# A change to a kernel

A Trainium2 kernel in raw Bass. Each change is traced through the code before it is run; then its result is given, and at the end why.

## The inputs

From the reference program:

~~~python
kernel_name = 'mk_adj_preln_d1_adj_r2_5e1ae0'
~~~

The reference program's inputs, by name, type and shape:

~~~text
x: float32 [32, 256, 512]
adj: float32 [32, 256, 256]
L0_gnn_n2e_q_w: float32 [512, 512]
L0_gnn_n2e_q_b: float32 [512]
L0_gnn_n2e_k_w: float32 [512, 512]
L0_gnn_n2e_k_b: float32 [512]
L0_gnn_n2e_v_w: float32 [512, 512]
L0_gnn_n2e_v_b: float32 [512]
L0_gnn_e2n_q_w: float32 [512, 512]
L0_gnn_e2n_q_b: float32 [512]
L0_gnn_e2n_k_w: float32 [512, 512]
L0_gnn_e2n_k_b: float32 [512]
L0_gnn_e2n_v_w: float32 [512, 512]
L0_gnn_e2n_v_b: float32 [512]
L0_gnn_norm1_g: float32 [512]
L0_gnn_norm1_b: float32 [512]
L0_gnn_norm2_g: float32 [512]
L0_gnn_norm2_b: float32 [512]
L0_gnn_norm3_g: float32 [512]
L0_gnn_norm3_b: float32 [512]
L0_gnn_ffn_w1: float32 [2048, 512]
L0_gnn_ffn_b1: float32 [2048]
L0_gnn_ffn_w2: float32 [512, 2048]
L0_gnn_ffn_b2: float32 [512]
~~~

## The kernel

This version passes the check below. Parts that the changes do not touch are left out, as marked.

~~~python
from contextlib import ExitStack
import concourse.bass as bass
from concourse import mybir
F32 = mybir.dt.float32
F32R = mybir.dt.float32r
BF16 = mybir.dt.bfloat16
ALU = mybir.AluOpType
ACT = mybir.ActivationFunctionType
AX_X = mybir.AxisListType.X
P = 128
B, N, D, H = 32, 256, 512, 8
HD = D // H
FF = 4 * D
DC = D // P
NT = N // P
PAIRS = H // 2
# ... lines 17 to 20 left out
SCALE = HD ** -0.5
# ... lines 22 to 27 left out
QUAD = 4
QUADS = H // QUAD
# ... lines 30 to 46 left out
class FeedWeights:
# ... lines 48 to 60 left out
    def place(self, i):
# ... lines 62 to 70 left out
    def source(self, m):
# ... lines 72 to 75 left out
        first = (n - DC) * 4 * P + (m % 2) * 2 * P
        return self.w2_dram[first:first + 2 * P, :].rearrange("(f p) d -> p f d", p=P)
# ... lines 78 to 87 left out
class Half:
    def __init__(self, att, batch, par, pos, before=None, side=None, ahead=True, turn=None):
        self.att, self.batch, self.par, self.pos = att, batch, par, pos
        self.before, self.side, self.ahead, self.turn = before, side, ahead, turn
        self.head0 = pos * H
        self.slot = slot_of(att, batch)
        self.is_first = att == 1 and isinstance(batch, int) and batch == 0
        self.is_second = att == 1 and isinstance(batch, int) and batch == 1
        self.is_last = att == 2 and self.slot == 1
        self.own_turn = self.is_first or (att == 2 and batch == 0)
        self.is_before_last = att == 2 and batch == B - 2
        self.is_last_edges = att == 1 and batch == B - 1
        self.pieces = END_PIECES if self.is_before_last else LAST_PIECES if self.is_last else SIDE_PIECES
        self.splits = END_SPLITS if self.is_before_last else LAST_SPLITS if self.is_last else SIDE_SPLITS
class Side:
    def __init__(self, att, batch, par):
        self.att, self.batch, self.par = att, batch, par
        self.slot = slot_of(att, batch)
        if att == 1:
            self.index = max(2 * batch - 1, 0)
        else:
            self.index = 2 * B - 1 if batch == B - 1 else 2 * batch + 2
        self.first = (GROUPS - 2) * self.index - 2
        self.by_pe = self.index < 4 or self.index == 2 * B - 1
        self.turned = 2 * min(self.index, 4) if self.by_pe else 2 * (self.index - 4)
        self.late = self.index == 2 * B - 1
    def projection(self, j):
        if self.att == 1:
            return "qk"[j % 2], 2 * ((j - 2) // 2)
        return "qk"[j // 4], 2 * (j % 2)
def first_half(k, par, before=True, side=True, ahead=True):
    return Half(1, k, par, 2 * k - 1,
                before=Half(2, k - 2, par, 2 * k - 2) if before else None,
                side=Side(2, k - 1, 1 - par) if side else None, ahead=ahead,
                turn=Side(1, k + 1, 1 - par) if k + 1 < B else None)
def second_half(k, par, side=True, ahead=True):
    return Half(2, k, par, 2 * k + 2,
                before=Half(1, k + 1, 1 - par, 2 * k + 1),
                side=Side(1, k + 2, par) if side else None, ahead=ahead,
                turn=Side(2, k + 1, 1 - par) if k + 2 < B else None)
def last_half(end):
    return Half(2, B - 1, 1, 2 * B - 1, before=end, ahead=False)
def at_least(engine, semaphore, value):
    if isinstance(value, int) and value <= 0:
        return
    engine.wait_ge(semaphore, value)
class Rows:
    def __init__(self, nc, ctx):
        def sb(name, shape, dt=F32):
            return ctx.enter_context(nc.sbuf_tensor(name, shape, dt))
        def sem(name):
            return ctx.enter_context(nc.semaphore(name))
        start = nc.sbuf_base
        place = (nc.sbuf_base + 31) // 32 * 32
        self.z1 = sb("z1", [P, RT, D])
        assert nc.sbuf_base == place + 4 * RT * D
        self.rows = {1: nc.alloc_sbuf_tensor_at("rows1", [P, PAIRS, NT * P], F32, offset=place)}
        self.pe_again = nc.alloc_sbuf_tensor_at("pe_again", [P, NT, D], F32, offset=place + 4 * NT * D)
        place = (nc.sbuf_base + 31) // 32 * 32
        self.z_blocks = sb("z_blocks", [P, DC, ROWS])
        assert nc.sbuf_base == place + 4 * DC * ROWS
        self.blocks = nc.alloc_sbuf_tensor_at("blocks", [P, DC, N], F32, offset=place)
        self.turned = nc.alloc_sbuf_tensor_at("turned", [P, 2, N], F32, offset=place + 4 * DC * N)
        self.adj_raw = nc.alloc_sbuf_tensor_at("adj_raw", [P, NT, N], F32, offset=place + 4 * (DC + 2) * N)
        place = (nc.sbuf_base + 31) // 32 * 32
        self.z_t = sb("z_t", [P, DC, ROWS])
        assert nc.sbuf_base == place + 4 * DC * ROWS
        self.pe = [nc.alloc_sbuf_tensor_at(f"pe{i}", [P, NT, D], F32, offset=place + i * 4 * NT * D) for i in range(2)]
        place = (nc.sbuf_base + 31) // 32 * 32
        self.z_t_hi, self.z_t_lo = sb("z_t_hi", [P, DC, ROWS], F32R), sb("z_t_lo", [P, DC, ROWS], F32R)
# ... lines 158 to 165 stand in the diff
        self.row_var, self.row_rstd = sb("row_var", [P, NT]), sb("row_rstd", [P, NT])
        self.gain2_c, self.bias2_c, self.b1_c = sb("gain2_c", [P, DC]), sb("bias2_c", [P, DC]), sb("b1_c", [P, FT])
        sb("between", [P, (nc.sbuf_base - start) % ROW_STEP and (ROW_STEP - (nc.sbuf_base - start) % ROW_STEP) // 4])
        self.heads_ps = [ctx.enter_context(nc.psum_tensor(f"heads_ps{i}", [P, 512], F32)) for i in range(2)]
        self.s_pv = sem("values_weighted")
        self.s_heads_part = sem("heads_part_ready")
        self.s_heads_t = sem("heads_t_ready")
        self.s_rows_ps = sem("rows_transposed")
        self.s_rows = sem("rows_ready")
        self.s_inv = sem("inv_sums_ready")
        self.s_biased = sem("residual_biased")
        self.s_res = sem("residual_added")
        self.s_row_stats = sem("row_stats_ready")
        self.s_row_var = sem("row_var_ready")
        self.s_row_rstd = sem("row_rstd_ready")
        self.s_ln = sem("rows_normalised")
        self.s_node = sem("node_stored")
        self.s_z_blocks = sem("z_blocks_loaded")
        self.s_z_turned = sem("z_turned")
        self.s_z_raw = sem("z_t_ready")
        self.s_z_hi = sem("z_t_hi_ready")
        self.s_z_lo = sem("z_t_lo_ready")
        self.s_passed = {"sp": sem("rows_passed_sp"), "dve": sem("rows_passed_dve")}
    def heads_across(self, act, h, p):
        pair = h.pos * PAIRS + p
        act.wait_ge(self.s_pv, h.head0 + 2 * p + 2)
        at_least(act, self.s_heads_t, pair)
        for a in range(2):
            own, other = slice(a * HD, (a + 1) * HD), slice((1 - a) * HD, (2 - a) * HD)
            last = act.activation(self.heads_part[own, :], self.heads_ps[p % 2][other, a * N:(a + 1) * N], ACT.Copy)
        last.then_inc(self.s_heads_part, 1)
    def heads_sum(self, dve, h, p):
        pair = h.pos * PAIRS + p
        dve.wait_ge(self.s_heads_part, pair + 1)
        at_least(dve, self.s_rows_ps, pair - 1)
        for a in range(2):
            own = slice(a * HD, (a + 1) * HD)
            last = dve.tensor_tensor(self.heads_t[p % 2][own, :], self.heads_ps[p % 2][own, a * N:(a + 1) * N],
                                     self.heads_part[own, :], ALU.add)
        last.then_inc(self.s_heads_t, 1)
    def transpose_heads(self, pe_eng, h, p):
        pair = h.pos * PAIRS + p
# ... lines 208 to 214 stand in the diff
        dve.wait_ge(self.s_inv, h.pos * QUADS + p // 2 + 1)
        dve.wait_ge(self.s_rows_ps, pair + 1)
        dve.tensor_tensor(self.rows[h.slot][:, p, :].rearrange("p (t a d) -> p t a d", t=NT, a=2),
                          self.heads_ps[p % 2][:, 0:NT * P].rearrange("p (t a d) -> p t a d", t=NT, a=2),
                          self.inv_sums[:, :, 2 * p:2 * p + 2].unsqueeze(3).to_broadcast([P, NT, 2, HD]), ALU.mult)\
            .then_inc(self.s_rows, 1)
    def residual(self, pool, h, src):
        pool.wait_ge(self.s_rows, (h.pos + 1) * PAIRS)
        for t in range(NT):
            r = self.rows[h.slot][:, :, t * P:(t + 1) * P]
            pool.wait_ge(self.s_biased, NT * h.pos + t + 1)
            add = pool.tensor_tensor(r, r, src[:, t, :].rearrange("p (c n) -> p c n", c=PAIRS), ALU.add)
        add.then_inc(self.s_res, 1)
    def row_moments(self, dve, h):
        dve.wait_ge(self.s_res, h.pos + 1)
        for t in range(NT):
            dve.bn_stats(self.row_stats[:, t, :], self.rows[h.slot][:, :, t * P:(t + 1) * P]).then_inc(self.s_row_stats, 1)
        for t in range(NT):
            dve.wait_ge(self.s_row_stats, h.pos * 2 * NT + t + 1)
            hold(dve, self.s_passed["dve"])
            dve.bn_aggr(self.row_mv[:, t, :], self.row_stats[:, t, :]).then_inc(self.s_row_stats, 1)
        dve.wait_ge(self.s_row_stats, (h.pos + 1) * 2 * NT)
        dve.tensor_scalar(self.row_var[:, :], self.row_mv[:, :, 1], LN_EPS, None, ALU.add).then_inc(self.s_row_var, 1)
    def row_power(self, pool, h):
        pool.wait_ge(self.s_row_var, h.pos + 1)
        pool.tensor_tensor(self.row_rstd[:, :], self.row_var[:, :], self.neg_half[:, :], ALU.pow)\
            .then_inc(self.s_row_rstd, 1)
    def normalise(self, pool, h):
        pool.wait_ge(self.s_row_rstd, h.pos + 1)
        for t in range(NT):
            r = self.rows[h.slot][:, :, t * P:(t + 1) * P]
            last = pool.tensor_scalar(r, r, self.row_mv[:, t, 0:1], self.row_rstd[:, t:t + 1], ALU.subtract, ALU.mult)
        last.then_inc(self.s_ln, 1)
    def z_turn(self, dve, r, c):
        if c == 0:
            dve.wait_ge(self.s_z_blocks, (r + 1) * 16 * (P // BLOCK))
        dve.transpose(self.z_t[:, c, :], self.z_blocks[:, c, :]).then_inc(self.s_z_turned, 1)
    def z_raw(self, act, r, c):
        act.wait_ge(self.s_z_turned, r * DC + c + 1)
        act.activation(self.z_t[:, c, :], self.z_t[:, c, :], ACT.Identity, bias=self.bias2_c[:, c:c + 1],
                       scale=self.gain2_c[:, c:c + 1]).then_inc(self.s_z_raw, 1)
    def z_split(self, engine, r, c):
        engine.wait_ge(self.s_z_raw, r * DC + c + 1)
        engine.tensor_copy(self.z_t_hi[:, c, :], self.z_t[:, c, :]).then_inc(self.s_z_hi, 1)
        engine.wait_ge(self.s_z_hi, r * DC + c + 1)
        engine.tensor_tensor(self.z_t_lo[:, c, :], self.z_t[:, c, :], self.z_t_hi[:, c, :].bitcast(F32), ALU.subtract)\
            .then_inc(self.s_z_lo, 1)
    def store_node(self, sp, half, node_rows):
        sp.wait_ge(self.s_ln, half.pos + 1)
        hold(sp, self.s_passed["sp"])
        for t in range(NT):
            sp.dma_start(node_rows[bass.ds(half.batch * N + t * P, P), :].rearrange("p (c n) -> p c n", c=PAIRS),
                         self.rows[half.slot][:, :, t * P:(t + 1) * P]).then_inc(self.s_node, 16)
        sp.wait_ge(self.s_node, (half.batch + 1) * 16 * NT)
        hold(sp, self.s_passed["sp"])
def attention_part(nc, x, adj, adj_t, w, columns, bv1_row, bv2_row, peeled_rows, node_rows, ff_columns, feed, late):
    with ExitStack() as ctx:
        def sb(name, shape, dt=F32):
            return ctx.enter_context(nc.sbuf_tensor(name, shape, dt))
        def ps(name):
            return ctx.enter_context(nc.psum_tensor(name, [P, 512], F32))
        def sem(name):
            return ctx.enter_context(nc.semaphore(name))
        taken = [0]
        def place(chunks, width):
            start = taken[0]
            taken[0] += chunks * width
            return feed.words(start, chunks * width).rearrange("p (c n) -> p c n", c=chunks)
        w_hi, w_lo = {}, {}
        for n in WEIGHTS:
            w_hi[n], w_lo[n] = place(DC, D), place(DC, D)
        q_hi = {1: sb("q1_hi", [P, PAIRS, N], F32R), 2: late.qk[0]}
        q_lo = {1: sb("q1_lo", [P, PAIRS, N], F32R), 2: late.qk[1]}
        k_hi = {1: sb("k1_hi", [P, PAIRS, N], F32R), 2: late.qk[2]}
        k_lo = {1: sb("k1_lo", [P, PAIRS, N], F32R), 2: late.qk[3]}
        pe_t_hi, pe_t_lo = [], []
        for i in range(2):
            pe_t_hi.append(place(DC, N))
            pe_t_lo.append(place(DC, N))
        edge_t_hi, edge_t_lo = place(DC, N), place(DC, N)
        v_both = {1: sb("v1", [P, NT, H, P], F32R),
                  2: place(NT, H * P).rearrange("p t (h n) -> p t h n", h=H)}
        pe = late.pe
        pe_again, blocks, turned, adj_raw = late.pe_again, late.blocks, late.turned, late.adj_raw
        mask = {a: sb(f"mask{a}", [P, NT, N], BF16) for a in (1, 2)}
# ... lines 300 to 305 stand in the diff
        rows, heads_ps, inv_sums, ident, neg_half = late.rows, late.heads_ps, late.inv_sums, late.ident, late.neg_half
        bv_row = {a: sb(f"bv{a}_row", [P, D]) for a in (1, 2)}
        col = {n: sb(f"{n}_col", [P, DC]) for n in COLUMN_VECTORS}
        neg_max = sb("neg_max", [P, QUAD, NT])
        sums = {a: sb(f"sums{a}", [P, NT, H]) for a in (1, 2)}
        x_stats, x_mv = sb("x_stats", [P, NT, BN_S]), sb("x_mv", [P, NT, BN_A])
        x_var, x_rstd, x_shift = (sb(n, [P, NT]) for n in ("x_var", "x_rstd", "x_shift"))
        bias_parts = sb("bias_parts", [P, 2 * DC])
        quad_ps = [ps(f"quad_ps{i}") for i in range(QUAD)]
        proj_ps = [ps(f"proj_ps{i}") for i in range(2)]
        feed_stage = [pe[0][:, :, :].rearrange("p t d -> p (t d)"), blocks[:, :, :].rearrange("p c n -> p (c n)")]
        s_columns = sem("columns_loaded")
        s_bv = sem("value_biases_loaded")
        s_stage = [sem(f"weights_staged{i}") for i in range(2)]
        s_w_hi = sem("weights_hi")
        s_w_lo = sem("weights_lo")
        s_w_scaled = sem("weights_scaled")
        s_w_bias = sem("weight_bias_products")
        s_b_bcast = sem("bias_broadcast")
        s_consts = sem("constants_ready")
        s_biases = sem("biases_ready")
        s_x = sem("x_loaded")
        s_x_stats = sem("x_stats_ready")
        s_x_var = sem("x_var_ready")
        s_x_rstd = sem("x_rstd_ready")
        s_x_shift = sem("x_shift_ready")
        s_pe = sem("pe_ready")
        s_pe_stored = sem("pe_stored")
        s_pe_again = sem("pe_again_loaded")
        s_adj = sem("adj_loaded")
        s_mask = sem("mask_ready")
        s_turn_ps = sem("turned_by_pe")
        s_t_hi, s_t_lo = sem("turned_by_pe_hi"), sem("turned_by_pe_lo")
        s_edge_stored = sem("edge_stored")
        s_blocks = sem("blocks_loaded")
        s_turned = sem("blocks_turned")
        s_b_hi, s_b_lo = sem("turned_blocks_hi"), sem("turned_blocks_lo")
        s_group = sem("proj_group_done")
        s_hi = sem("proj_hi_ready")
        s_lo = sem("proj_lo_ready")
        s_scores = sem("scores_done")
        s_max = sem("max_ready")
        s_exp = sem("exp_ready")
        s_probs_t = sem("probs_transposed")
        s_pt_hi = sem("probs_t_hi_ready")
        s_pt_lo = sem("probs_t_lo_ready")
        s_pv, s_rows, s_inv, s_biased = late.s_pv, late.s_rows, late.s_inv, late.s_biased
        s_res, s_ln = late.s_res, late.s_ln
        s_ff_columns = sem("ff_columns_loaded")
        s_passed = {e: sem(f"passed_{e}") for e in ("sp", "pool", "dve")}
        edge_rows = nc.dram_tensor("edge_rows", [N, D], F32).ap()
        HALVES = 2 * len(WEIGHTS)
        CH = DC // 2
        stage = [rows[a][:, :, :].rearrange("p (c a) n -> p c (a n)", c=CH) for a in (1, 2)]
        def v_parts(slot, t, lo):
            quarters = v_both[slot][:, t, :, :].rearrange("p h n -> p (h n)").rearrange("p (c x d) -> p c x d", x=4, d=HD)
            return quarters[:, :, 1:3, :] if lo else quarters[:, :, 0::3, :]
        def mask_number(att, batch):
            if att == 1:
                return 0 if isinstance(batch, int) and batch == 0 else 2 * batch - 1
            if isinstance(batch, int) and batch == B - 1:
                return 2 * B - 1
            return 2 * batch + 2
        def schedule(do_setup, do_project, do_half, do_drain):
            do_setup()
            start = Half(1, 0, 0, 0, side=Side(1, 1, 1), ahead=False)
            do_half(start)
            do_half(Half(1, 1, 1, 1, before=start, ahead=False))
            do_project(Side(2, 0, 0))
            for k in range(B - 2):
                do_half(second_half(k, k % 2, ahead=k + 3 < B))
                do_half(first_half(k + 2, k % 2, ahead=k + 3 < B))
            end = second_half(B - 2, 0, side=False, ahead=False)
            end.side = Side(2, B - 1, 1)
            do_half(end)
            do_project(end.side)
            last = last_half(end)
            last.side = end.side
            do_half(last)
            do_drain(last)
        block = ctx.enter_context(nc.Block())
        @block.sync
        def _(sp):
            def load_x(batch, par):
                hold(sp, s_passed["sp"])
                sp.dma_start(pe[par][:, :, :], x[bass.ds(batch * N, N), :].rearrange(
                    "(t p) d -> p t d", p=P)).then_inc(s_x, 16)
            def load_adj(att, batch):
                src = adj_t if att == 1 else adj
                hold(sp, s_passed["sp"])
                sp.dma_start(adj_raw[:, :, :], src[bass.ds(batch * N, N), :].rearrange(
                    "(t p) n -> p t n", p=P)).then_inc(s_adj, 16)
            def store_pe(batch, par):
                sp.wait_ge(s_pe, batch + 1)
                hold(sp, s_passed["sp"])
                sp.dma_start(peeled_rows[bass.ds(batch * N, N), :].rearrange(
                    "(t p) d -> p t d", p=P), pe[par][:, :, :]).then_inc(s_pe_stored, 16)
            def load_blocks(side):
                if side.att == 1:
                    sp.wait_ge(s_pe_stored, (side.batch + 1) * 16)
                    src = peeled_rows[side.batch * N:(side.batch + 1) * N, :]
                else:
                    sp.wait_ge(s_edge_stored, side.batch * 16 * NT)
                    src = edge_rows[:, :]
                hold(sp, s_passed["sp"])
                at_least(sp, s_b_lo, side.turned)
                hold(sp, s_passed["sp"])
                for b in range(P // BLOCK):
                    sp.dma_start(blocks[b * BLOCK:(b + 1) * BLOCK, :, :].rearrange("j c (a i) -> j c a i", i=BLOCK),
                                 src.rearrange("(a j) (c n) -> j c a n", j=BLOCK, c=DC)
                                 [:, :, :, b * BLOCK:(b + 1) * BLOCK]).then_inc(s_blocks, 16)
            def store_edge(half):
                sp.wait_ge(s_ln, half.pos + 1)
                hold(sp, s_passed["sp"])
                for t in range(NT):
                    sp.dma_start(edge_rows[t * P:(t + 1) * P, :].rearrange("p (c n) -> p c n", c=PAIRS),
                                 rows[half.slot][:, :, t * P:(t + 1) * P]).then_inc(s_edge_stored, 16)
            def load_feed(*halves):
                for i in halves:
                    at = feed.place(i)[0]
# ... lines 426 to 457 left out
            def half(h):
                if h.att == 2:
# ... lines 460 to 471 left out
                    if h.ahead:
                        sp.wait_ge(s_res, h.before.pos + 1)
# ... lines 474 to 528 left out
        def _(pool):
            def build_mask(att, batch, head0):
                number = mask_number(att, batch)
                pool.wait_ge(s_adj, (number + 1) * 16)
                at_least(pool, s_max, head0)
# ... lines 534 to 536 left out
            def setup():
                pool.memset(ident[:, :], 0.0).then_inc(s_consts, 1)
                pool.wait_ge(s_consts, 1)
                pool.affine_select(out=ident[:, :], in_=ident[:, :], compare_op=ALU.not_equal, fill=1.0,
# ... lines 541 to 549 left out
            def bias_ahead(h):
                if h.att == 2:
                    pool.wait_ge(s_pe_again, (h.batch + 1) * 16)
                else:
                    pool.wait_ge(s_pe_stored, max(h.batch + 1, 2) * 16)
                    pool.wait_ge(s_max, h.head0 + 1)
# ... lines 556 to 558 left out
            def split_turned(side):
                hi, lo = (pe_t_hi[side.par], pe_t_lo[side.par]) if side.att == 1 else (edge_t_hi, edge_t_lo)
                if side.att == 1:
                    pool.wait_ge(s_group, Side(2, side.batch - 2, side.par).first + 4)
                else:
                    pool.wait_ge(s_group, Side(2, side.batch - 1, side.par).first + GROUPS)
                for j in range(2):
                    raw = blocks[:, 0:2, :] if j else turned[:, :, :]
                    s = (slice(None), slice(2 * j, 2 * j + 2), slice(None))
# ... lines 568 to 574 left out
            def half(h):
                if h.is_first:
                    build_mask(1, 1, 0)
                elif h.is_second:
                    build_mask(2, 0, h.head0)
                elif h.is_before_last:
                    build_mask(2, B - 1, H * (2 * B - 2))
                elif h.side is not None and not h.is_last:
                    if h.att == 2:
                        build_mask(1, h.batch + 2, h.head0)
                    else:
                        build_mask(2, h.batch - 1, h.head0)
# ... lines 587 to 604 left out
        def _(pe_eng):
            mm, tr = pe_eng.matmul, pe_eng.transpose
            def three(out, stat_hi, stat_lo, mov_hi, mov_lo, first, last):
                mm(out, stat_hi, mov_hi, start=first, stop=False)
                mm(out, stat_hi, mov_lo, start=False, stop=False)
                return mm(out, stat_lo, mov_hi, start=False, stop=last)
            def side_piece(side, j, c):
                m, bank = side.first + j, proj_ps[j % 2]
                last = None
                if j < 2:
                    if c == 0:
                        at_least(pe_eng, s_hi, side.first + 1 + j + 2 * side.late)
                        at_least(pe_eng, s_lo, side.first + 1 + j + 2 * side.late)
                    if c == 0 and j == 0:
                        if side.att == 1:
                            pe_eng.wait_ge(s_pe, side.batch + 1)
                        else:
                            pe_eng.wait_ge(s_ln, max(2 * side.batch, 1))
                    chunk = 2 * j + c
                    for t in range(NT):
                        src = pe[side.par][:, t, chunk * P:(chunk + 1) * P] if side.att == 1 else \
                            rows[slot_of(1, side.batch)][:, chunk, t * P:(t + 1) * P]
                        last = tr(bank[:, c * N + t * P:c * N + (t + 1) * P], src, ident[:, :])
                    if c == 1:
                        last.then_inc(s_turn_ps, 1)
                    return
                if c == 0:
                    at_least(pe_eng, s_hi, m - 1)
                    at_least(pe_eng, s_lo, m - 1)
                    if side.by_pe and j in ((4, 5) if side.late else (2, 3)):
                        pe_eng.wait_ge(s_t_hi, side.turned + j % 2 + 1)
                        pe_eng.wait_ge(s_t_lo, side.turned + j % 2 + 1)
                if j < 6:
                    kind, pair0 = side.projection(j)
                    name = ("n2e_" if side.att == 1 else "e2n_") + kind + "_w"
                    edge = side.att == 2 and kind == "k"
                    hi, lo = (edge_t_hi, edge_t_lo) if edge else (pe_t_hi[side.par], pe_t_lo[side.par])
                    o = (pair0 + c) * P
                    for d in range(DC):
                        if c == 0 and d % 2 == 0 and j == (2 if side.att == 1 else 4) and not side.by_pe:
                            pe_eng.wait_ge(s_b_hi, side.turned + d // 2 + 1)
                            pe_eng.wait_ge(s_b_lo, side.turned + d // 2 + 1)
                        if side.by_pe and (j, c, d) == (4 if side.late else 2, 0, 2):
                            pe_eng.wait_ge(s_t_hi, side.turned + 2)
                            pe_eng.wait_ge(s_t_lo, side.turned + 2)
                        last = three(bank[:, c * N:(c + 1) * N], w_hi[name][:, d, o:o + P], w_lo[name][:, d, o:o + P],
                                     hi[:, d, :], lo[:, d, :], d == 0, d == DC - 1)
                else:
                    name = "n2e_v_w" if side.att == 1 else "e2n_v_w"
                    hi, lo = (edge_t_hi, edge_t_lo) if side.att == 2 else (pe_t_hi[side.par], pe_t_lo[side.par])
                    t = j - 6
                    for d in range(2 * c, 2 * c + 2):
                        last = three(bank[:, :], hi[:, d, t * P:(t + 1) * P], lo[:, d, t * P:(t + 1) * P],
                                     w_hi[name][:, d, :], w_lo[name][:, d, :], d == 0, d == DC - 1)
                if c == 1:
                    last.then_inc(s_group, 1)
            def scores(h, p):
                if p == 0:
                    first = Side(h.att, h.batch, h.par).first
                    pe_eng.wait_ge(s_hi, first + 6)
                    pe_eng.wait_ge(s_lo, first + 6)
                if p % 2 == 0:
                    at_least(pe_eng, s_pt_lo, h.head0 + 2 * p)
                for t in range(NT):
                    s = slice(t * P, (t + 1) * P)
                    for q, k in ((q_hi, k_hi), (q_hi, k_lo), (q_lo, k_hi)):
                        for a in range(2):
                            own, bank = slice(a * HD, (a + 1) * HD), quad_ps[2 * (p % 2) + a]
                            last = mm(bank[:, t * N:(t + 1) * N], q[h.slot][own, p, s], k[h.slot][own, p, :],
                                      start=q is q_hi and k is k_hi, stop=q is q_lo)
                last.then_inc(s_scores, 1)
            def transpose_probs(h, u):
# ... lines 677 to 684 stand in the diff
                    first = Side(h.att, h.batch, h.par).first
                    pe_eng.wait_ge(s_hi, first + GROUPS)
                    pe_eng.wait_ge(s_lo, first + GROUPS)
                at_least(pe_eng, s_rows, h.pos * PAIRS + p - 1)
                for a in range(2):
                    u = 2 * p + a
                    pe_eng.wait_ge(s_pt_hi, h.head0 + u + 1)
                    pe_eng.wait_ge(s_pt_lo, h.head0 + u + 1)
                    out = heads_ps[p % 2][:, a * N:(a + 1) * N]
                    for j in range(NT):
                        v = v_both[h.slot][:, j, u, :]
                        mm(out, v, probs_t_hi[:, u % QUAD, j, :], start=j == 0, stop=False)
                        last = mm(out, v, probs_t_lo[:, u % QUAD, j, :], start=False, stop=j == NT - 1)
                    last.then_inc(s_pv, 1)
            def bias_product(n):
                pe_eng.wait_ge(s_stage[n % 2], 16 * (n // 2 + 1))
                raw = stage[n % 2]
                if n < HALVES - 2:
                    pe_eng.wait_ge(s_columns, 16 * len(COLUMN_VECTORS))
                    for o in range(DC):
                        for c in range(CH):
                            d = CH * (n % 2) + c
                            last = mm(quad_ps[n % 2][:, o:o + 1], raw[:, c, o * P:(o + 1) * P],
                                      col["norm1_b"][:, d:d + 1], start=c == 0, stop=c == CH - 1)
                else:
                    pe_eng.wait_ge(s_b_bcast, 1)
                    for c in range(CH):
                        d = CH * (n % 2) + c
                        last = mm(heads_ps[0][:, :], probs[:, 0, :, :].rearrange("p t n -> p (t n)")[:, d * P:(d + 1) * P],
                                  raw[:, c, :], start=d == 0, stop=d == DC - 1)
                last.then_inc(s_w_bias, 1)
            def setup():
                pe_eng.wait_ge(s_consts, 2)
                side = Side(1, 0, 0)
                for what, n in SETUP_ORDER:
                    if what == "g":
                        if n in (2, 3, 6):
                            pe_eng.wait_ge(s_w_hi, {2: 2, 3: 4, 6: 6}[n])
                            pe_eng.wait_ge(s_w_lo, {2: 2, 3: 4, 6: 6}[n])
                        side_piece(side, n, 0)
                        side_piece(side, n, 1)
                    elif n >= HALVES - 4:
                        bias_product(n)
                pe_eng.wait_ge(s_w_hi, HALVES)
                pe_eng.wait_ge(s_w_lo, HALVES)
                pe_eng.wait_ge(s_biases, 2)
            def project(side):
                for j, c in BETWEEN_PIECES if side.late else [(j, c) for j in range(GROUPS) for c in range(2)]:
                    side_piece(side, j, c)
            def side_pieces(h, q, place):
                if h.side is not None:
                    for j, c in h.pieces[q][place]:
                        side_piece(h.side, j, c)
            def half(h):
                for q in range(QUADS):
                    scores(h, 2 * q)
                    scores(h, 2 * q + 1)
                    if q == 0 and h.own_turn:
                        for j, c in TURNS:
                            side_piece(h.side, j, c)
                    side_pieces(h, q, 0)
                    for u in range(q * QUAD, (q + 1) * QUAD):
                        transpose_probs(h, u)
                    if q or h.before is not None:
                        late.transpose_heads(pe_eng, h if q else h.before, (2 * q - 2) % PAIRS)
                        late.transpose_heads(pe_eng, h if q else h.before, (2 * q - 1) % PAIRS)
                    side_pieces(h, q, 1)
                    weigh_values(h, 2 * q)
                    side_pieces(h, q, 2)
                    weigh_values(h, 2 * q + 1)
            def drain(h):
                pass
            schedule(setup, project, half, drain)
        @block.scalar
        def _(act):
            def project_hi(side, j):
                m, bank = side.first + j, proj_ps[j % 2]
                if j < 2:
                    act.wait_ge(s_turn_ps, side.turned + j + 1)
                    dst = pe_t_hi[side.par] if side.att == 1 else edge_t_hi
                    act.activation(dst[:, 2 * j:2 * j + 2, :].rearrange("p c n -> p (c n)"), bank[:, :], ACT.Copy)\
                        .then_inc(s_t_hi, 1)
                    return
                act.wait_ge(s_group, m + 1)
                if j < 6:
                    kind, pair0 = side.projection(j)
                    for c in range(2):
                        src, ch = bank[:, c * N:(c + 1) * N], pair0 + c
                        dst = k_hi if kind == "k" else q_hi
                        name = ("n2e_" if side.att == 1 else "e2n_") + kind + "_b"
                        last = act.activation(dst[side.slot][:, ch, :], src, ACT.Identity, bias=col[name][:, ch:ch + 1])
                    last.then_inc(s_hi, 1)
                else:
                    t = j - 6
                    act.activation(v_parts(side.slot, t, 0), bank[:, :].rearrange("p (c a d) -> p c a d", c=PAIRS, a=2),
                                   ACT.Copy).then_inc(s_hi, 1)
            def exps(h, u):
                act.wait_ge(s_max, h.head0 + u + 1)
                at_least(act, s_pv, h.head0 + u - u % QUAD)
                for t in range(NT):
                    last = act.activation(probs[:, u % QUAD, t, :], quad_ps[u % QUAD][:, t * N:(t + 1) * N], ACT.Exp,
                                          bias=neg_max[:, u % QUAD, t:t + 1], scale=-1.0,
                                          accum_out=sums[h.slot][:, t, u:u + 1])
                last.then_inc(s_exp, 1)
            def probs_hi(h, u):
                act.wait_ge(s_probs_t, h.head0 + u + 1)
                at_least(act, s_pv, h.head0 + u - u % QUAD)
                act.activation(probs_t_hi[:, u % QUAD, :, :].rearrange("p t n -> p (t n)"), quad_ps[u % QUAD][:, :],
                               ACT.Copy).then_inc(s_pt_hi, 1)
            def x_relu(batch, par):
                act.wait_ge(s_x_shift, batch + 1)
                for t in range(NT):
                    last = act.activation(pe[par][:, t, :], pe[par][:, t, :], ACT.Relu,
                                          bias=x_shift[:, t:t + 1], scale=x_rstd[:, t:t + 1])
                last.then_inc(s_pe, 1)
            def weight_hi(n):
                name = WEIGHTS[n // 2]
                if n < HALVES - 4:
                    act.wait_ge(s_stage[n % 2], 16 * (n // 2 + 1))
                else:
                    act.wait_ge(s_w_scaled, n - (HALVES - 4) + 1)
                act.activation(w_hi[name][:, CH * (n % 2):CH * (n % 2) + CH, :], stage[n % 2], ACT.Copy)\
                    .then_inc(s_w_hi, 1)
            def setup():
                act.wait_ge(s_columns, 16 * len(COLUMN_VECTORS))
                for what, n in SETUP_ORDER:
                    if what == "w":
                        weight_hi(n)
                        if n == 0:
# ... lines 814 to 819 left out
            def feed_hi(i):
                at, loads = feed.place(i)
# ... lines 822 to 828 left out
            def side_splits(h, q, place):
                if h.side is not None:
                    for j in h.splits[q][place]:
                        project_hi(h.side, j)
            def half(h):
                for q in range(QUADS):
                    if q == 0 and h.before is not None:
                        late.heads_across(act, h.before, PAIRS - 1)
# ... lines 837 to 841 left out
                    for u in range(q * QUAD, (q + 1) * QUAD):
                        exps(h, u)
                    side_splits(h, q, 0)
                    for u in range(q * QUAD, (q + 1) * QUAD):
# ... lines 846 to 864 left out
        def _(dve):
            def project_lo(side, j):
                m, bank = side.first + j, proj_ps[j % 2]
                if j < 2:
                    dve.wait_ge(s_t_hi, side.turned + j + 1)
                    hi, lo = (pe_t_hi[side.par], pe_t_lo[side.par]) if side.att == 1 else (edge_t_hi, edge_t_lo)
                    s = (slice(None), slice(2 * j, 2 * j + 2), slice(None))
# ... lines 872 to 884 left out
                else:
                    t = j - 6
                    dve.tensor_tensor(v_parts(side.slot, t, 1), bank[:, :].rearrange("p (c a d) -> p c a d", c=PAIRS, a=2),
                                      v_parts(side.slot, t, 0).bitcast(F32), ALU.subtract).then_inc(s_lo, 1)
            def maxima(h, u):
                if u == 0:
                    dve.wait_ge(s_mask, mask_number(h.att, h.batch) + 1)
                if u % 2 == 0:
                    dve.wait_ge(s_scores, h.pos * PAIRS + u // 2 + 1)
                for t in range(NT):
                    s = quad_ps[u % QUAD][:, t * N:(t + 1) * N]
                    last = dve.tensor_tensor_reduce(s, s, mask[h.slot][:, t, :], -SCALE, 3e38, ALU.add, ALU.min,
                                                    neg_max[:, u % QUAD, t:t + 1])
                last.then_inc(s_max, 1)
            def probs_lo(h, u):
                dve.wait_ge(s_pt_hi, h.head0 + u + 1)
                dve.tensor_tensor(probs_t_lo[:, u % QUAD, :, :].rearrange("p t n -> p (t n)"), quad_ps[u % QUAD][:, :],
                                  probs_t_hi[:, u % QUAD, :, :].rearrange("p t n -> p (t n)").bitcast(F32),
                                  ALU.subtract).then_inc(s_pt_lo, 1)
            def inverse_sums(h, q):
                dve.wait_ge(s_exp, h.head0 + (q + 1) * QUAD)
                own = slice(q * QUAD, (q + 1) * QUAD)
                dve.reciprocal(inv_sums[:, :, own], sums[h.slot][:, :, own]).then_inc(s_inv, 1)
# ... lines 908 to 929 left out
            def weight_lo(n):
# ... lines 931 to 941 left out
                s = (slice(None), slice(CH * (n % 2), CH * (n % 2) + CH), slice(None))
                dve.tensor_tensor(w_lo[name][s], stage[n % 2], w_hi[name][s].bitcast(F32), ALU.subtract)\
                    .then_inc(s_w_lo, 1)
            def setup():
# ... lines 946 to 948 left out
                for c in range(DC):
                    last = dve.tensor_copy(probs[:, 0, :, :].rearrange("p t n -> p (t n)")[:, c * P:(c + 1) * P],
# ... lines 951 to 961 left out
                dve.tensor_copy(bias_parts[:, 0:DC], quad_ps[0][:, 0:DC]).then_inc(s_biases, 1)
                dve.wait_ge(s_biases, 1)
                dve.tensor_tensor(bias_parts[:, DC:2 * DC], quad_ps[1][:, 0:DC], bias_parts[:, 0:DC], ALU.add)\
# ... lines 965 to 969 left out
                dve.tensor_tensor(bv_row[2][:, :], heads_ps[0][:, :], bv_row[2][:, :], ALU.add).then_inc(s_b_bcast, 1)
                dve.wait_ge(s_b_bcast, 4)
                dve.tensor_copy(bias_parts[:, 0:1], neg_half[:, 0:1]).then_inc(s_biases, 1)
            def feed_lo(i):
                m, at = feed.ORDER[i], feed.place(i)[0]
# ... lines 975 to 988 left out
            def side_splits(h, q, place):
                if h.side is not None:
                    for j in h.splits[q][place]:
                        project_lo(h.side, j)
            def half(h):
                for q in range(QUADS):
# ... lines 995 to 997 left out
                    for u in range(q * QUAD, (q + 1) * QUAD):
                        maxima(h, u)
                    ended = h if q else h.before
                    if ended is not None:
                        late.heads_sum(dve, ended, (2 * q - 1) % PAIRS)
# ... lines 1003 to 1010 left out
                    for u in range(q * QUAD, (q + 1) * QUAD):
                        probs_lo(h, u)
                        if u % QUAD < 2 and ended is not None:
                            if u == QUAD and h.att == 2 and not h.is_last:
                                dve.wait_ge(s_pe_again, (h.batch + 1) * 16)
                            late.head_rows(dve, ended, (2 * q - 2 + u % QUAD) % PAIRS)
# ... lines 1017 to 1032 left out
def feed_forward_part(nc, x, node_rows, feed, late, row_vectors, out):
    with ExitStack() as ctx:
        def sb(name, shape, dt=F32):
            return ctx.enter_context(nc.sbuf_tensor(name, shape, dt))
        def ps(name):
            return ctx.enter_context(nc.psum_tensor(name, [P, 512], F32))
        def sem(name):
            return ctx.enter_context(nc.semaphore(name))
        z = [sb("z0", [P, RT, D]), late.z1]
        xr = [sb(f"xr{i}", [P, RT, D]) for i in range(2)]
        z_blocks, z_t_hi, z_t_lo = late.z_blocks, late.z_t_hi, late.z_t_lo
        hid = [sb(f"hid{i}", [P, ROWS]) for i in range(2)]
        hid_hi = [sb(f"hid_hi{i}", [P, ROWS], F32R) for i in range(2)]
        hid_lo = [sb(f"hid_lo{i}", [P, ROWS], F32R) for i in range(2)]
        gain2, bias2, gain3, bias3, b2_row = (sb(n, [P, D]) for n in ("gain2", "bias2", "gain3", "bias3", "b2_row"))
        gain2_c, bias2_c, b1_c = late.gain2_c, late.bias2_c, late.b1_c
        neg_half2 = sb("neg_half2", [P, RT])
        stats, mv = sb("stats", [P, RT, BN_S]), sb("mv", [P, RT, BN_A])
        var, rstd = sb("var", [P, RT]), sb("rstd", [P, RT])
# ... lines 1052 to 1091 left out
        def _(sp):
# ... lines 1093 to 1103 left out
            def load_feed(i):
                at = feed.place(i)[0]
# ... lines 1106 to 1186 left out
        def _(pe_eng):
            mm, tr = pe_eng.matmul, pe_eng.transpose
# ... lines 1189 to 1204 left out
            def outcome(r, f):
# ... lines 1206 to 1211 left out
                for t in range(RT):
                    if f == 0 and not (isinstance(r, int) and r == 0):
                        pe_eng.wait_ge(f_sum, (r - 1) * RT + t + 1)
                    s = slice(t * P, (t + 1) * P)
# ... lines 1216 to 1227 left out
            def do_pass(r, par, i, last=False):
                for f in range(FT):
                    hidden(r, f)
                    if isinstance(r, int) and r == 0 and f == 1:
                        late.transpose_heads(pe_eng, last_rows, PAIRS - 2)
                        late.transpose_heads(pe_eng, last_rows, PAIRS - 1)
# ... lines 1234 to 1238 left out
        def _(act):
            def feed_hi(i):
                at, loads = feed.place(i)
# ... lines 1242 to 1244 left out
            def setup():
                late.heads_across(act, last_rows, PAIRS - 1)
# ... lines 1247 to 1260 left out
        def _(dve):
# ... lines 1262 to 1265 left out
            def feed_lo(i):
                m, at = feed.ORDER[i], feed.place(i)[0]
# ... lines 1268 to 1270 left out
            def setup():
                late.heads_sum(dve, last_rows, PAIRS - 1)
# ... lines 1273 to 1307 left out
            def do_pass(r, par, i, last=False):
                for f in range(FT):
                    split(r, f)
                    if isinstance(r, int) and r == 0:
                        if feed.FIRST + f < feed.HALVES:
                            feed_lo(feed.FIRST + f)
                        if f == 1:
                            late.head_rows(dve, last_rows, PAIRS - 2)
                            late.head_rows(dve, last_rows, PAIRS - 1)
# ... lines 1317 to 1339 left out
        late = Rows(nc, ctx)
# ... lines 1341 to 1377 left out
~~~

## The check

Each version is built for the chip and then run in the instruction-level simulator with its race detector on. The run must end, and the outputs must be finite and agree with the reference within bounds. A version can fail by a data race, a semaphore race, a deadlock, NaN or inf, wrong values, a read of memory that it has not written, or a refusal by the build. The simulator fills memory that was never written with NaN and refuses most reads of bytes that still belong to an earlier tile.

## Change 1, to the kernel above

~~~diff
--- before.py
+++ after.py
@@ -158,8 +158,16 @@
         assert nc.sbuf_base == place + 8 * DC * ROWS
         self.qk = [nc.alloc_sbuf_tensor_at(n, [P, PAIRS, N], F32R, offset=place + i * 4 * PAIRS * N)
                    for i, n in enumerate(("q2_hi", "q2_lo", "k2_hi", "k2_lo"))]
-        self.heads_part, self.heads_t = sb("heads_part", [P, N]), [sb(f"heads_t{i}", [P, N]) for i in range(2)]
+        self.heads_part = sb("heads_part", [P, N])
+        place = (nc.sbuf_base + 31) // 32 * 32
+        self.heads_t = [sb(f"heads_t{i}", [P, N]) for i in range(2)]
+        assert nc.sbuf_base == place + 8 * N
+        self.heads_words = [nc.alloc_sbuf_tensor_at(f"heads_words{i}", [P, N], F32R, offset=place + i * 4 * N)
+                            for i in range(2)]
+        place = (nc.sbuf_base + 31) // 32 * 32
         self.ident = sb("ident", [P, P])
+        assert nc.sbuf_base == place + 4 * P
+        self.ident_words = nc.alloc_sbuf_tensor_at("ident_words", [P, P], F32R, offset=place)
         self.neg_half = sb("neg_half", [P, NT])
         self.inv_sums = sb("inv_sums", [P, NT, H])
         self.row_stats, self.row_mv = sb("row_stats", [P, NT, BN_S]), sb("row_mv", [P, NT, BN_A])
@@ -208,7 +216,8 @@
         pe_eng.wait_ge(self.s_heads_t, pair + 1)
         for t in range(NT):
             s = slice(t * P, (t + 1) * P)
-            last = pe_eng.transpose(self.heads_ps[p % 2][:, s], self.heads_t[p % 2][:, s], self.ident[:, :])
+            last = pe_eng.transpose(self.heads_ps[p % 2][:, s].bitcast(F32R), self.heads_words[p % 2][:, s],
+                                    self.ident_words[:, :])
         last.then_inc(self.s_rows_ps, 1)
     def head_rows(self, dve, h, p):
         pair = h.pos * PAIRS + p
@@ -300,6 +309,7 @@
         shared = (nc.sbuf_base + 31) // 32 * 32
         probs = sb("probs", [P, QUAD, NT, N])
         assert nc.sbuf_base == shared + 4 * QUAD * NT * N
+        probs_words = nc.alloc_sbuf_tensor_at("probs_words", [P, QUAD, NT, N], F32R, offset=shared)
         probs_t_hi = sb("probs_t_hi", [P, QUAD, NT, N], F32R)
         probs_t_lo = nc.alloc_sbuf_tensor_at("probs_t_lo", [P, QUAD, NT, N], F32R, offset=shared)
         late.rows[2] = sb("rows2", [P, PAIRS, NT * P])
@@ -677,8 +687,8 @@
                 pe_eng.wait_ge(s_exp, h.head0 + u + 1)
                 for j in range(NT):
                     for t in range(NT):
-                        last = tr(quad_ps[u % QUAD][:, j * N + t * P:j * N + (t + 1) * P],
-                                  probs[:, u % QUAD, t, j * P:(j + 1) * P], ident[:, :])
+                        last = tr(quad_ps[u % QUAD][:, j * N + t * P:j * N + (t + 1) * P].bitcast(F32R),
+                                  probs_words[:, u % QUAD, t, j * P:(j + 1) * P], late.ident_words[:, :])
                 last.then_inc(s_probs_t, 1)
             def weigh_values(h, p):
                 if p == 0:
~~~

### Trace

1. Hunks in order.
   - (a) `Rows.__init__`: `heads_part` and `heads_t` are created in the same order. F32R aliases `heads_words0/1` lie over `heads_t0/1`, and `ident_words` lies over `ident`. Two asserts are added.
   - (b) `transpose_heads`: the output `heads_ps[p % 2][:, s]` is bitcast to F32R. The data comes from `heads_words` and the identity from `ident_words`.
   - (c) `attention_part`: F32R alias `probs_words` at `shared`, over `probs`.
   - (d) `transpose_probs`: output `quad_ps[...]` bitcast, data from `probs_words`, identity from `late.ident_words`.
   - No semaphore, wait or loop count changes.

2. Placement in (a). `heads_part` is [128, 256] F32, 1024 bytes per partition. `place` is then `nc.sbuf_base` rounded up to 32. The two `heads_t` tensors take 2 * 1024 = 2048 bytes, and `assert nc.sbuf_base == place + 8 * N` asks for 8 * 256 = 2048, so it holds. `heads_words{i}` sits at `place + i * 1024`, with i = 0 on `heads_t0` and i = 1 on `heads_t1`. `ident` is 128 * 4 = 512 bytes, and the second assert asks for `4 * P` = 512. All three sizes are multiples of 32, so no padding falls between the pieces.

3. Does an alias move the allocator's base? `place` for `ident` is recomputed after the `heads_words` calls, so an advanced base would still satisfy that assert and would only cost space. The code already shows the base standing still: `probs_t_lo` is placed at `shared` with the same call, and `pe` lies inside the bytes that `z_t` already counted. The aliases therefore add no bytes, and `between` computes the same padding as before.

4. Placement in (c). `probs` is [128, 4, 2, 256] F32, 8192 bytes per partition, with `assert nc.sbuf_base == shared + 4 * QUAD * NT * N` giving 4 * 4 * 2 * 256 = 8192. `probs_words` has the same shape and start, so index [p, u, t, n] names the same word in both. `probs_t_lo` also lies there. Three names now cover one region.

5. Who writes the bytes of `probs_words`? No line writes under that name. `exps` writes `probs[:, u % QUAD, t, :]` and ends with `last.then_inc(s_exp, 1)`. The reader keeps `pe_eng.wait_ge(s_exp, h.head0 + u + 1)`. For h.head0 = 0, u = 0 the wait is 1; for u = 5 it is 6, on slot 1; for u = 7 it is 8, on slot 3. The bytes are written by then, and NaN fill is a property of memory, not of a name. No unwritten byte is read.

6. Who overwrites those bytes afterwards? `probs_lo` writes `probs_t_lo[:, u % QUAD]` after `dve.wait_ge(s_pt_hi, h.head0 + u + 1)`. `probs_hi` raises that after `act.wait_ge(s_probs_t, h.head0 + u + 1)`, which the last transpose of head u increments. The chain transpose, ACT copy, DVE subtract orders the new read before the overwrite. For u = 4, `exps` waits `at_least(act, s_pv, h.head0 + 4)`, by which time all four `probs_t_lo` slots have been used. An address-based race check sees the same intervals as before.

7. `heads_words`: `heads_sum` writes both halves of `heads_t[p % 2]`, partitions 0-63 and 64-127, each [64, 256], and increments `s_heads_t` on the second. The reader waits `pe_eng.wait_ge(self.s_heads_t, pair + 1)`. Overwriting by pair + 2 waits `at_least(dve, self.s_rows_ps, pair - 1)` evaluated with its own pair: pair 2 waits for 1, meaning pair 0's transposes are done; pair 127 waits for 126, meaning pair 125's are done. The increment is only on the second DVE op; the increment point is unchanged and the DVE queue is strict FIFO by the Trainium skill's TensorE page. The new name closes.

8. `ident_words`: written as `ident` by `memset` and `affine_select` on Pool. `pe_eng.wait_ge(s_consts, 2)` opens PE's setup before any transpose. The identity holds only 0.0 and 1.0, which any reduced form of F32R keeps exactly. `late.ident_words` exists because `Rows` is built before its use in `attention_part`. The feed-forward call at `f == 1` goes through `late` as well.

9. Shapes and banks. A head transpose is [128,128] into columns s of a 512-column bank, t = 0 and 1, giving columns 0-127 and 128-255. Probability transposes write `j * N + t * P`: 0, 128, 256, 384, the whole 2 KiB bank. The bitcast F32 to F32R keeps 4 bytes, so offsets and counts stand. The output and data dtypes are both F32R, as the Trainium skill's PSUM page wants when it says that transposes write the input dtype uncast. Both operands are F32R, so no F32 operand is mixed with them.

10. Does the transpose's `first_mm` behaviour change? Four transposes share a bank. Nothing accumulates among them, and the later readers are ACT and DVE, so cleared bits do no harm. The following `weigh_values` group on `heads_ps` starts with `start=j == 0` for each a; its order is unchanged.

11. Are the values rounded? `probs` and `heads_t` hold full fp32 words, never rounded by a write to F32R. The code treats F32R as coarser than F32: `probs_hi` copies into `probs_t_hi` and `probs_lo` keeps the remainder. If the PE rounded its data operand here, `probs_t_lo` would become about zero and both probabilities and head outputs would lose their low bits. The PSUM page says a transpose writes its input uncast, and the operation is a move rather than a product sum. On that statement the word arrives whole, and `quad_ps` read as F32 by `probs_hi` and `probs_lo` still holds the same number. The page names no F32R transpose, so some risk stays.

12. Could the build refuse an F32R operand whose producer wrote F32? Each input is a separate tensor handle of dtype F32R, not a bitcast of the F32 producer; only the PSUM output is bitcast. A check that follows a handle to its writers finds no F32 write on these handles. A check by address would find `exps` and `heads_sum` writing F32. The Trainium skill does not say which exists, and no printed line shows a refusal. The bitcast form on an AP is already in use: `w_hi[name][s].bitcast(F32)`.

13. Weighing. Placement, ordering, shapes and liveness all close. The riskiest new access is `probs_words` read by PE; it is ordered by `pe_eng.wait_ge(s_exp, h.head0 + u + 1)` before and by `act.wait_ge(s_probs_t, h.head0 + u + 1)` after. Remaining doubts are a builder rule on rounded F32R producers, then rounding inside the transpose. Neither follows from the code, so the forecast is a pass.

Verdict before the run: it passes the check (chance of passing: 68 in 100).

### Result

The version read memory that it had not written, or went out of bounds.

~~~text
RuntimeError: Attempt to read data for sbuf tensor ident_words_62 (id: 29) accessed memory that's potentially conflicting with
  - ident (line 137, 
~~~

## Why change 1 failed

Another version passed the same check. Against the failing version (the hunks that bear on the fault; 2 others are left out):

~~~diff
--- before.py
+++ after.py
@@ -158,16 +158,8 @@
         assert nc.sbuf_base == place + 8 * DC * ROWS
         self.qk = [nc.alloc_sbuf_tensor_at(n, [P, PAIRS, N], F32R, offset=place + i * 4 * PAIRS * N)
                    for i, n in enumerate(("q2_hi", "q2_lo", "k2_hi", "k2_lo"))]
-        self.heads_part = sb("heads_part", [P, N])
-        place = (nc.sbuf_base + 31) // 32 * 32
-        self.heads_t = [sb(f"heads_t{i}", [P, N]) for i in range(2)]
-        assert nc.sbuf_base == place + 8 * N
-        self.heads_words = [nc.alloc_sbuf_tensor_at(f"heads_words{i}", [P, N], F32R, offset=place + i * 4 * N)
-                            for i in range(2)]
-        place = (nc.sbuf_base + 31) // 32 * 32
+        self.heads_part, self.heads_t = sb("heads_part", [P, N]), [sb(f"heads_t{i}", [P, N]) for i in range(2)]
         self.ident = sb("ident", [P, P])
-        assert nc.sbuf_base == place + 4 * P
-        self.ident_words = nc.alloc_sbuf_tensor_at("ident_words", [P, P], F32R, offset=place)
         self.neg_half = sb("neg_half", [P, NT])
         self.inv_sums = sb("inv_sums", [P, NT, H])
         self.row_stats, self.row_mv = sb("row_stats", [P, NT, BN_S]), sb("row_mv", [P, NT, BN_A])
@@ -216,8 +208,7 @@
         pe_eng.wait_ge(self.s_heads_t, pair + 1)
         for t in range(NT):
             s = slice(t * P, (t + 1) * P)
-            last = pe_eng.transpose(self.heads_ps[p % 2][:, s].bitcast(F32R), self.heads_words[p % 2][:, s],
-                                    self.ident_words[:, :])
+            last = pe_eng.transpose(self.heads_ps[p % 2][:, s], self.heads_t[p % 2][:, s], self.ident[:, :])
         last.then_inc(self.s_rows_ps, 1)
     def head_rows(self, dve, h, p):
         pair = h.pos * PAIRS + p
@@ -309,7 +300,6 @@
         shared = (nc.sbuf_base + 31) // 32 * 32
         probs = sb("probs", [P, QUAD, NT, N])
         assert nc.sbuf_base == shared + 4 * QUAD * NT * N
-        probs_words = nc.alloc_sbuf_tensor_at("probs_words", [P, QUAD, NT, N], F32R, offset=shared)
         probs_t_hi = sb("probs_t_hi", [P, QUAD, NT, N], F32R)
         probs_t_lo = nc.alloc_sbuf_tensor_at("probs_t_lo", [P, QUAD, NT, N], F32R, offset=shared)
         late.rows[2] = sb("rows2", [P, PAIRS, NT * P])
@@ -683,13 +673,24 @@
                             last = mm(bank[:, t * N:(t + 1) * N], q[h.slot][own, p, s], k[h.slot][own, p, :],
                                       start=q is q_hi and k is k_hi, stop=q is q_lo)
                 last.then_inc(s_scores, 1)
-            def transpose_probs(h, u):
-                pe_eng.wait_ge(s_exp, h.head0 + u + 1)
-                for j in range(NT):
-                    for t in range(NT):
-                        last = tr(quad_ps[u % QUAD][:, j * N + t * P:j * N + (t + 1) * P].bitcast(F32R),
-                                  probs_words[:, u % QUAD, t, j * P:(j + 1) * P], late.ident_words[:, :])
-                last.then_inc(s_probs_t, 1)
+            def transpose_probs(h, q):
+                for own in range(2):
+                    for p in (2 * q, 2 * q + 1):
+                        if own:
+                            pe_eng.wait_ge(s_first_rows, h.pos * PAIRS + p + 1)
+                        else:
+                            pe_eng.wait_ge(s_exp, h.head0 + 2 * p + 2)
+                        for j in range(NT):
+                            for t in range(NT):
+                                for a in range(2):
+                                    u, half_rows = (2 * p + (a ^ own)) % QUAD, slice(a * HD, (a + 1) * HD)
+                                    first = j * N + t * P + a * HD
+                                    last = tr(quad_ps[u][:, first:first + HD],
+                                              probs[half_rows, u, t, j * P:(j + 1) * P], ident[half_rows, half_rows])
+                        if own:
+                            last.then_inc(s_probs_t, 2)
+                        else:
+                            last.then_inc(s_first_rows, 1)
             def weigh_values(h, p):
                 if p == 0:
                     first = Side(h.att, h.batch, h.par).first
~~~

The deciding rule is in the check's text: most reads of bytes that still belong to an earlier tile are refused. The message applies it to `ident_words` against `ident`.

`memset(ident[:, :], 0.0)` and `affine_select(out=ident[:, :]...)` write under the name `ident`. `alloc_sbuf_tensor_at("ident_words", ..., offset=place)` lays a second tensor over those bytes, and no printed line writes through it. PE then reads `late.ident_words[:, :]`. The first such read is likely `transpose_probs` at u = 0: the first half has `before=None`, so no `transpose_heads` precedes it. `probs_words` and `heads_words` have no writer under their own names either; the run stopped on `ident_words`.

The passing kernel also overlaps tensors, but `probs_t_lo` over `probs` is written by `probs_lo` under its own name before PE reads it.

The repair drops the four alias tensors (two `heads_words`, `ident_words`, `probs_words`) and their reads, and PE again reads `ident`, `heads_t` and `probs`. That removes the cause. Its half-row transposes are a separate change.

Only the checker objects to this fault: both names mean the same bytes, and `pe_eng.wait_ge(s_consts, 2)` and `s_exp` are kept. Whether an F32R transpose keeps every low bit on a chip is not run; the Trainium skill's PSUM page says only that transposes write the input dtype uncast.

The trace in hindsight. Step 8 went wrong, on `ident_words`; step 5 had left the same gap for `probs_words`. Step 5 found that "No line writes under that name", then dismissed it with "NaN fill is a property of memory, not of a name". That answers the NaN rule and leaves the second rule of the check, on bytes belonging to another tile, untested. Step 8 repeats it: "written as `ident`" was set down and closed. Step 7 closes `heads_words` the same way, and step 12 even counts the absence of a writer on the handle in favour of the change.

Comparing with `probs_t_lo`, which has its own writer `probs_lo`, would have shown the difference before the run.

Step 7 rests on strict FIFO for the increment on the second DVE op to cover the first. The Trainium skill's VectorE page gives another ground: the second write starts in another quadrant, so it is held until the first finishes. Step 13 calls `probs_words` the riskiest access and leaves only two doubts, a builder rule and rounding; the run stopped on `ident_words`, under neither of them.

The doubt of step 11 was not settled by this run, and the passing version has no F32R transposes in these two functions. The doubt of step 12 did not come true: a version is built before it is run, and this one stopped at a read.

To carry over. When a change lays a second SBUF tensor over a live one to reinterpret its dtype, check that the bytes are written under the new name before they are read under it. For most reads, correct order and identical addresses do not satisfy this simulator.
